# A change to a kernel

A Trainium2 kernel in raw Bass. Each change is traced through the code before it is run; then its result is given, and at the end why.

## The inputs

The reference program's inputs, by name, type and shape:

~~~text
x: float32 [16, 128, 128]
ctx_1024: float32 [16, 128, 128]
L0_attn_Wq: float32 [128, 128]
L0_attn_Wk: float32 [128, 128]
L0_attn_Wv: float32 [128, 128]
L0_xattn_Wq: float32 [128, 128]
L0_xattn_bq: float32 [128]
L0_xattn_Wk: float32 [128, 128]
L0_xattn_bk: float32 [128]
L0_xattn_Wv: float32 [128, 128]
L0_xattn_bv: float32 [128]
L0_xattn_Wo: float32 [128, 128]
L0_xattn_bo: float32 [128]
L0_ffn_router_w: float32 [8, 128]
L0_ffn_expert_weights: float32 [8, 128, 128]
~~~

## The kernel

This version passes the check below. Parts that the changes do not touch are left out, as marked.

~~~python
from contextlib import ExitStack
import numpy as np
import concourse.bass as bass
from concourse import mybir
from concourse.alu_op_type import AluOpType as ALU
ACT = mybir.ActivationFunctionType
AX = mybir.AxisListType
F32 = mybir.dt.float32
BF16 = mybir.dt.bfloat16
B, N, C = 16, 128, 128
H, D = 16, 8
E = 8
GB = 4
NG = B // GB
TW = GB * N
HALF = H // 2
TERMS = 6
SLOTS = 8
# ... lines 19 to 25 stand in the diff
        self.i, self.c, self.per = i, c, per
    def __add__(self, k):
        return Step(self.i, self.c + k, self.per)
    def count(self, per=1, more=0):
        static = per * self.c + more
        return static if self.i is None else self.i * (per * self.per) + static
    def turn(self, per=1, more=0):
        static = per * (self.c // 4) + more
        return static if self.i is None else self.i * per + static
    def slot(self, n):
        return self.c % n
    def ring(self):
        group = self.c // 4
        return group % 2 if self.i is None else (self.i + group) % 2
def build(nc, x, ctx_in, wq1, wk1, wv1, wq2, bq2, wk2, bk2, wv2, bv2, wo2, bo2, router, experts,
          constants, out):
    with ExitStack() as stack:
        def sb(name, shape, dt=F32):
            return stack.enter_context(nc.sbuf_tensor(name, shape, dt))
        def sem(name):
            return stack.enter_context(nc.semaphore(name))
        ps01 = stack.enter_context(nc.psum_tensor("ps01", [128, 2, 512], F32))
        ps23 = stack.enter_context(nc.psum_tensor("ps23", [128, 2, 512], F32))
        ps4 = stack.enter_context(nc.psum_tensor("ps4", [128, 512], F32))
        ps5 = stack.enter_context(nc.psum_tensor("ps5", [128, 512], F32))
        ps6 = stack.enter_context(nc.psum_tensor("ps6", [128, 512], F32))
        ps7 = stack.enter_context(nc.psum_tensor("ps7", [128, 512], F32))
        constants_s = sb("constants_s", [128, 5, 128])
        ident_s, order_s, rotate_s, cos_s, sin_s = (constants_s[:, n, :] for n in range(5))
        ident_b = sb("ident_b", [128, 128], BF16)
        raw = sb("raw", [128, 7, 128])
        wt = sb("wt", [128, 9, 128])
        Q1, RQ1, K1, RK1, V1, Q2, K2, V2, O2 = range(9)
        bqk_raw, bqk = sb("bqk_raw", [128, 2]), sb("bqk", [128, 2])
        brow = sb("brow", [1, 2, 128])
        bvo = sb("bvo", [128, 2, 128])
# ... lines 62 to 64 left out
        zero_rows = sb("zero_rows", [128, B * N], BF16)
# ... lines 66 to 68 left out
        zeros = sb("zeros", [128, HALF * D])
        hid = sb("hid", [128, B, C])
        context = sb("context", [128, B, C])
        stats = sb("stats", [128, B, 6])
# ... lines 73 to 85 stand in the diff
        smax = [sb(f"smax{q}", [128, 2, HALF]) for q in range(2)]
        shift = [sb(f"shift{q}", [128, 2, 2, HALF], BF16) for q in range(2)]
        shift_t = [sb(f"shift_t{q}", [4 * HALF, N], BF16) for q in range(2)]
        probs = [sb(f"probs{q}", [128, 2, 2, 4, N]) for q in range(2)]
# ... lines 90 to 97 left out
        g_l, g_p, g_w, g_q, g_r = (sb(f"g_{n}", [128, B, E]) for n in "lpwqr")
        g_first = [sb(f"g_first{k}", [128, B, E]) for k in range(2)]
        g_s = sb("g_s", [128, 7, B])
        xe = [sb(f"xe{q}", [128, N]) for q in range(2)]
# ... lines 102 to 108 stand in the diff
            sem(n) for n in ("pool_const", "dve_const", "kst_zero", "w_ps", "w_sb", "fill_out"))
        x_stats = sem("x_stats")
        ln_step = {k: sem(f"ln_step_{k}") for k in (SELF, CROSS, FFN)}
        rstd_done = {k: sem(f"rstd_done_{k}") for k in (SELF, CROSS, FFN)}
        PROJECT = ("xh_done",
                   "x_ps",
                   "x_sb",
                   "proj",
                   "q_read", "k_read",
# ... lines 118 to 123 stand in the diff
                  "vpad_done", "pv",
                  "ot_sb", "ot_ps",
# ... lines 126 to 133 stand in the diff
         f_xe, f_y, f_acc, f_term, f_terms, f_sums, f_result, f_out) = (
            sem(f"ffn_{n}") for n in ("xh", "x_ps", "x_sb", "logits", "exp", "link", "gate",
                                      "xe", "y", "acc", "term", "terms", "sums", "result", "out"))
        def need(eng, s, value):
            if not (isinstance(value, int) and value <= 0):
                eng.wait_ge(s, value)
        def groups(eng, body):
            body(Step(None, 0, 1), True)
            with eng.Fori(1, NG - 1) as i:
                body(Step(i, 0, 1), True)
            body(Step(None, NG - 1, 1), False)
# ... lines 145 to 162 left out
        def of_group(t, g):
            return t[:, bass.ds(g.count(GB), GB)]
        def batches(ap):
            return ap.rearrange("p (b n) -> p b n", b=GB)
        def part_of(o, n, g):
            return part[o][:, n, bass.ds(g.count(TW), TW)]
        block = stack.enter_context(nc.Block())
        @block.sync
        def _(sp):
            sp.dma_start(constants_s[:, :, :], constants.rearrange("k r c -> r k c")).then_inc(const_in, 16)
            for n, w in enumerate((wq1, wk1, wv1, wq2, wk2, wv2, wo2)):
                sp.dma_start(raw[:, n, :], w).then_inc(self_weights_in if n < 3 else weights_in, 16)
            for n, v in enumerate((bq2, bk2)):
                sp.dma_start(bqk_raw[:, n:n + 1], v.rearrange("(c a) -> c a", a=1)).then_inc(weights_in, 16)
            for n, v in enumerate((bv2, bo2)):
                sp.dma_start(brow[:, n, :], v.rearrange("(a c) -> a c", a=1)).then_inc(weights_in, 16)
            sp.dma_start(router_raw[:, :], router).then_inc(weights_in, 16)
            sp.dma_start(context[:, :, :], ctx_in.rearrange("b n c -> n b c")).then_inc(ctx_in_done, 16)
# ... lines 181 to 187 stand in the diff
                             minus_ones[:, :].unsqueeze(1).broadcast_to([2, 2, HALF * TW])).then_inc(fill_out, 16)
# ... lines 189 to 198 stand in the diff
            def attend(ph):
                def load(b):
# ... lines 201 to 213 stand in the diff
                    b = t + 1
                    if live(b):
# ... lines 216 to 233 stand in the diff
            for g in range(NG):
                own = slice(GB * g, GB * (g + 1))
                sp.wait_ge(f_result, GB * (g + 1))
                sp.dma_start(out[own].rearrange("b n c -> n b c"), hid[:, own, :]).then_inc(f_out, 16)
            sp.wait_ge(f_out, 16 * NG)
        @block.tensor
        def _(pe):
            pe.wait_ge(const_in, 16)
            pe.wait_ge(self_weights_in, 16 * 3)
            for n, (src, order) in enumerate(((0, order_s), (0, rotate_s), (1, order_s), (1, rotate_s), (2, ident_s))):
                last = pe.matmul(ps01[:, n // 4, 128 * (n % 4):128 * (n % 4) + 128], raw[:, src, :], order, start=True, stop=True)
            last.then_inc(w_ps, 1)
            pe.wait_ge(w_sb, 1)
            def prepare_weights():
                pe.wait_ge(weights_in, 16 * 9)
                pe.wait_ge(dve_const, 2)
                for n, order in enumerate((order_s, order_s, ident_s, ident_s)):
                    pe.matmul(ps6[:, 128 * n:128 * n + 128], raw[:, 3 + n, :], order, start=True, stop=True)
                pe.matmul(ps7[:, 0:2], order_s, bqk_raw[:, :], start=True, stop=True)
                pe.matmul(ps7[:, 8:8 + E], router_raw[:, :], ident_s[0:E, 0:E], start=True, stop=True)
# ... lines 254 to 289 stand in the diff
                        if b.slot(2) == 0:
                            pe.wait_ge(stack_in[ph, b.slot(4) // 2], b.turn(48, 48))
                    need(pe, S[ph, "max_done"], b.count(4, 2 * u + a - 1))
                    for p in range(4 * u, 4 * u + 4):
                        last = pe.matmul(ps01[:, a, N * (p % 4):N * (p % 4) + N], qst[:, q, p, own], kst[:, q, a, p, own],
                                         start=True, stop=True)
                    last.then_inc(S[ph, "s_ps"], 1)
                def shifted(b, u, a):
                    q, own = b.ring(), slice(N * b.slot(4), N * b.slot(4) + N)
                    if u == 0 and a == 0:
                        pe.wait_ge(shift_in[ph, b.slot(4)], b.turn(16, 16))
                    need(pe, S[ph, "exp_done"], b.count(4, 2 * u + a - 1))
                    for p in range(4 * u, 4 * u + 4):
                        last = pe.matmul(ps23[:, a, N * (p % 4):N * (p % 4) + N], kst[:, q, a, p, own], qst[:, q, p, own],
                                         start=True, stop=True)
                    last.then_inc(S[ph, "r_ps"], 1)
                def weigh(b, r):
# ... lines 307 to 310 left out
                    for s in range(2):
                        for j in range(4):
                            p = 2 * j + s
                            last = pe.matmul(ps4[32 * j:32 * j + 32, N * r:N * r + N], vpad[b.slot(2)][:, 4 * r + j, s, :],
# ... lines 315 to 318 left out
                def step(t):
# ... lines 320 to 333 left out
                    if live(b):
                        pe.wait_ge(S[ph, "ot_sb"], b.count(1, 1))
                        need(pe, S[ph, "att_done"], b.count(1))
                        for r in range(2):
                            last = pe.transpose(ps6[:, N * r:N * r + N], ot[b.slot(2)][:, r, :], ident_s)
# ... lines 339 to 354 left out
                    if ph == CROSS and live(b):
                        pe.wait_ge(S[ph, "att_sb"], b.count(1, 1))
                        pe.matmul(ps7[:, N:N + C], att_t[b.slot(2)][:, :], wt[:, O2, :], start=True,
                                  stop=True).then_inc(S[ph, "y_ps"], 1)
                    if live(t + -1):
                        weigh(t + -1, 1)
# ... lines 361 to 367 stand in the diff
            def front(g):
                if g >= 1:
                    pe.wait_ge(f_xsb, g)
                    for b in range(GB * (g - 1), GB * g):
                        last = pe.matmul(ps01[:, 1, E * b:E * b + E], xt_all[:, b, :], router_t[:, :], start=True, stop=True)
                    if g == NG:
                        last.then_inc(f_logits, 1)
                if g < NG:
                    pe.wait_ge(f_xh, g + 1)
                    if g == 0:
                        pe.wait_ge(S[CROSS, "max_done"], 4 * B)
# ... lines 379 to 394 stand in the diff
                y = (ps23, ps01)[b.slot(2)]
                pe.wait_ge(f_xe, b.count(1, 1))
                if b.i is None and b.c == 1:
                    pe.wait_ge(f_link, 2)
                need(pe, f_acc, b.count(6, -6))
                need(pe, f_term, b.count(2, -2))
                for h, first in enumerate((0, 3, 6)):
                    bank = (y[:, 0], y[:, 1], (ps4, ps6)[b.slot(2)][:, :])[h]
                    count = (3, 3, 2)[h]
                    last = pe.matmul(bank[:, 0:count * C], xe[b.slot(2)][:, :],
                                     experts_s[:, first:first + count, :].rearrange("h e o -> h (e o)"), start=True, stop=True)
                last.then_inc(f_y, 1)
# ... lines 407 to 409 left out
        def _(act):
            act.dma_start(hid[:, 0:GB, :], x[0:GB].rearrange("b n c -> n b c")).then_inc(x_first, 16)
            act.dma_start(hid[:, GB:B, :], x[GB:B].rearrange("b n c -> n b c")).then_inc(x_in, 16)
            act.wait_ge(w_ps, 1)
            nc.scalar.copy(wt[:, 0:4, :].rearrange("i n o -> i (n o)"), ps01[:, 0])
            nc.scalar.copy(wt[:, 4, :], ps01[:, 1, 0:128]).then_inc(w_sb, 1)
            def copy_weights():
                act.wait_ge(w_ps, 2)
                nc.scalar.copy(wt[:, 5:9, :].rearrange("i n o -> i (n o)"), ps6[:, :])
                nc.scalar.copy(bqk[:, :], ps7[:, 0:2])
                nc.scalar.copy(router_t[:, :], ps7[:, 8:8 + E])
                nc.scalar.copy(bvo[:, :, :].rearrange("n a c -> n (a c)"), ps7[:, 128:384]).then_inc(w_sb, 1)
# ... lines 422 to 453 stand in the diff
                        act.wait_ge(S[ph, "r_ps"], b.count(4, 2 * u + a + 1))
                        if u == 0:
                            need(act, S[ph, "pv"], b.count(1, -1))
                        nc.scalar.activation(probs[b.slot(2)][:, u, a, :, :].rearrange("m p n -> m (p n)"), ps23[:, a, :],
                                             ACT.Exp, scale=D ** -0.5).then_inc(S[ph, "exp_done"], 1)
                def step(t):
                    b = t + 1
                    if live(b):
                        act.wait_ge(S[ph, "shift_ps"], b.count(1, 1))
                        old = b + -2
                        if live(old):
                            act.wait_ge(shift_in[ph, old.slot(4)], old.turn(16, 16))
                        nc.scalar.copy(shift_t[b.slot(2)][:, :], ps5[0:4 * HALF, 0:N // 2].bitcast(BF16)).then_inc(
                            S[ph, "shift_sb"], 1)
                    if live(t):
                        exponentials(t, 0)
                    b = t + -3
                    if ph == CROSS and live(b):
                        act.wait_ge(S[ph, "att_ps"], b.count(1, 1))
                        need(act, S[ph, "y_ps"], b.count(1, -1))
                        nc.scalar.copy(att_t[b.slot(2)][:, :], ps7[:, 0:N]).then_inc(S[ph, "att_sb"], 1)
                    if live(t):
                        exponentials(t, 1)
                    b = t + -1
                    if live(b):
                        act.wait_ge(S[ph, "pv"], b.count(1, 1))
                        need(act, S[ph, "ot_ps"], b.count(1, -1))
                        nc.scalar.copy(ot[b.slot(2)][:, :, :].rearrange("c r n -> c (r n)"), ps4[:, 0:2 * N]).then_inc(
                            S[ph, "ot_sb"], 1)
                    if ph == SELF and t.i is None and t.c == B + 1:
                        copy_inputs(CROSS, Step(None, 0, 1))
                    if ph == CROSS and t.i is None and t.c > B:
                        front(t.c - B - 1)
                steps(act, step)
            def front(g):
# ... lines 489 to 501 stand in the diff
            def copy_tile(b):
                need(act, f_y, b.count(1, -1))
                nc.scalar.copy(xe[b.slot(2)][:, :], xt_all[:, b.count(), :]).then_inc(f_xe, 1)
# ... lines 505 to 518 left out
        def _(dve):
# ... lines 520 to 524 left out
            def layernorm(done, k, first, end):
# ... lines 526 to 529 left out
                nc.vector.tensor_tensor(ln_c[:, own], stats[:, own, 2], stats[:, own, 5], ALU.add).then_inc(ln, 1)
                dve.wait_ge(ln, before + 3)
                nc.vector.tensor_scalar(mean[:, own], ln_a[:, own], 0.5, None, ALU.mult).then_inc(ln, 1)
                nc.vector.scalar_tensor_tensor(ln_d[:, own], ln_b[:, own], 0.25, ln_b[:, own], ALU.mult, ALU.mult).then_inc(ln, 1)
                dve.wait_ge(ln, before + 5)
                nc.vector.scalar_tensor_tensor(ln_e[:, own], ln_c[:, own], 1.0 / C, ln_d[:, own], ALU.mult, ALU.add).then_inc(ln, 1)
                dve.wait_ge(ln, before + 6)
                nc.vector.tensor_scalar(ln_f[:, own], ln_e[:, own], EPS, None, ALU.add).then_inc(ln, 1)
            def normalise(g, k, last_read, done):
                dve.wait_ge(rstd_done[k], g.count(1, 1))
                need(dve, last_read, g.count(1))
                for j in range(GB):
# ... lines 542 to 571 stand in the diff
                        need(dve, S[ph, "shift_done"], b.count(1, -1))
                    for a in range(2):
                        dve.wait_ge(S[ph, "s_ps"], b.count(4, 2 * u + a + 1))
# ... lines 575 to 577 left out
                def step(t):
# ... lines 579 to 594 left out
                    if ph == CROSS and live(b):
                        dve.wait_ge(S[ph, "y_ps"], b.count(1, 1))
                        dve.wait_ge(S[ph, "bias_done"], b.count(1, 1))
                        nc.vector.tensor_tensor(hid[:, b.count(), :], ps7[:, N:N + C], hid[:, b.count(), :],
                                                ALU.add).then_inc(S[ph, "hid_done"], 1)
                    b = t + (-3 if ph == SELF else -4)
                    if live(b):
                        dve.wait_ge(S[ph, "hid_done"], b.count(1, 1))
                        nc.vector.bn_stats(stats[:, b.count(), :], hid[:, b.count(), :]).then_inc(S[ph, "stat_done"], 1)
# ... lines 604 to 610 stand in the diff
                steps(dve, step)
            def front(g):
                dve.wait_ge(rstd_done[FFN], g + 1)
                if g >= 2:
# ... lines 615 to 621 stand in the diff
            take_stats(0, GB)
            layernorm(x_stats, SELF, 0, GB)
            dve.wait_ge(x_in, 16)
            take_stats(GB, 2 * GB)
            inputs(SELF, Step(None, 0, 1))
            take_stats(2 * GB, B)
            layernorm(x_stats, SELF, GB, B)
# ... lines 629 to 635 stand in the diff
            attend(CROSS)
            layernorm(S[CROSS, "stat_done"], FFN, B - GB, B)
            front(NG - 1)
# ... lines 639 to 696 left out
        def _(pool):
            nc.gpsimd.memset(minus_half[:, :], -0.5)
            nc.gpsimd.memset(minus_ones[:, :], -1.0)
            nc.gpsimd.memset(zero_rows[:, :], 0.0).then_inc(pool_const, 1)
            pool.wait_ge(pool_const, 1)
            def root(k, *of):
                for g in of:
# ... lines 704 to 727 stand in the diff
                        last.then_inc(S[ph, "vpad_done"], 1)
                    b = t + -2
                    if live(b):
                        row = hid[:, b.count(), :]
                        if ph == SELF:
                            pool.wait_ge(S[ph, "att_done"], b.count(1, 1))
                            nc.gpsimd.tensor_tensor(row, att[b.slot(2)][:, :, :].rearrange("n h d -> n (h d)"), row,
                                                    ALU.add).then_inc(S[ph, "hid_done"], 1)
                        else:
                            nc.gpsimd.tensor_tensor(row, bvo[:, 1, :], row, ALU.add).then_inc(S[ph, "bias_done"], 1)
                    b = t + 2
                    if live(b):
                        q = b.slot(2)
                        pool.wait_ge(S[ph, "max_done"], b.count(4, 4))
                        need(pool, S[ph, "shift_ps"], b.count(1, -1))
                        nc.gpsimd.tensor_tensor(shift[q][:, :, 0, :], smax[q][:, :, :],
                                                zeros[:, 0:H].rearrange("n (a p) -> n a p", a=2), ALU.add).then_inc(S[ph, "shift_hi"], 1)
                        pool.wait_ge(S[ph, "shift_hi"], b.count(1, 1))
                        nc.gpsimd.tensor_tensor(shift[q][:, :, 1, :], smax[q][:, :, :], shift[q][:, :, 0, :],
                                                ALU.subtract).then_inc(S[ph, "shift_done"], 1)
                    if ph == SELF and t.i is None and t.c == B - 1:
                        root(CROSS, 0)
                    if ph == CROSS and t.i is None and B - 1 <= t.c < B + NG - 2:
                        root(FFN, t.c - B + 1)
                steps(pool, step)
            def constants():
# ... lines 754 to 757 left out
                for e in range(E):
                    last = nc.gpsimd.memset(falling[:, e:e + 1], float(E - e))
                last.then_inc(pool_const, 1)
                pool.wait_ge(pool_const, 2)
                for q in range(2):
                    for s in range(2):
                        last = nc.gpsimd.memset(vpad[q][:, :, s, 2 * D * s + D:2 * D * s + 2 * D], 1.0)
                last.then_inc(pool_const, 1)
# ... lines 766 to 776 stand in the diff
                pool.wait_ge(f_term, b.count(2, 2))
                need(pool, f_result, b.count(1, -1))
                nc.gpsimd.tensor_tensor(terms[q][:, :], t0[:, :], t1[:, :], ALU.add).then_inc(f_terms, 1)
                pool.wait_ge(f_acc, b.count(6, 6))
                nc.gpsimd.tensor_tensor(sums[q][:, :], s0[:, :], s1[:, :], ALU.add).then_inc(f_sums, 1)
                pool.wait_ge(f_terms, b.count(1, 1))
                pool.wait_ge(f_sums, b.count(1, 1))
                nc.gpsimd.tensor_tensor(hid[:, b.count(), :], terms[q][:, :], sums[q][:, :], ALU.add).then_inc(f_result, 1)
# ... lines 785 to 818 left out
~~~

## The check

Each version is built for the chip and then run in the instruction-level simulator with its race detector on. The run must end, and the outputs must be finite and agree with the reference within bounds. A version can fail by a data race, a semaphore race, a deadlock, NaN or inf, wrong values, a read of memory that it has not written, or a refusal by the build. The simulator fills memory that was never written with NaN and refuses most reads of bytes that still belong to an earlier tile.

## Change 1, to the kernel above

~~~diff
--- before.py
+++ after.py
@@ -19,7 +19,8 @@
 ROWS = TERMS * D
 SHIFT_ROWS = slice(ROWS, ROWS + 4)
 STORED = B * N // 2
-SELF, CROSS, FFN = "self", "cross", "ffn"
+SELF, CONTEXT, CROSS, FFN = "self", "context", "cross", "ffn"
+Q, K, CONTEXT_K = range(3)
 EPS = 1e-5
 class Step:
     def __init__(self, i, c, per=4):
@@ -73,13 +74,13 @@
         mean, rstd = sb("mean", [128, B]), sb("rstd", [128, B])
         ln_a, ln_b, ln_c, ln_d, ln_e, ln_f = (sb(f"ln_{n}", [128, B]) for n in "abcdef")
         xh = sb("xh", [128, GB, C])
-        cg = sb("cg", [128, GB, C])
-        xt, ct = sb("xt", [128, TW]), sb("ct", [128, TW])
+        xg = sb("xg", [128, GB, C])
+        xt = sb("xt", [128, TW])
         rope_a = [sb(f"rope_a{o}", [128, TW]) for o in range(2)]
         rope_b = [sb(f"rope_b{o}", [128, TW]) for o in range(2)]
         full = [sb(f"full{o}", [128, TW]) for o in range(2)]
         rest = [sb(f"rest{o}", [128, TW]) for o in range(2)]
-        part = [sb(f"part{o}", [128, 3, B * N], BF16) for o in range(2)]
+        part = [sb(f"part{o}", [128, 3, B * N], BF16) for o in (Q, K, CONTEXT_K)]
         vall = sb("vall", [128, B, C])
         qst = sb("qst", [128, 2, HALF, TW], BF16)
         kst = sb("kst", [128, 2, 2, HALF, TW], BF16)
@@ -102,7 +103,7 @@
         term = [[sb(f"term{q}{h}", [128, C]) for h in range(2)] for q in range(2)]
         terms, sums = [sb(f"terms{q}", [128, C]) for q in range(2)], [sb(f"sums{q}", [128, C]) for q in range(2)]
         acc = [[sb(f"acc{q}{h}", [128, C]) for h in range(2)] for q in range(2)]
-        scratch = [nc.dram_tensor(f"scratch{o}", [2, SLOTS, 64, B * N], BF16).ap() for o in range(2)]
+        scratch = [nc.dram_tensor(f"scratch{o}", [2, SLOTS, 64, B * N], BF16).ap() for o in (Q, K, CONTEXT_K)]
         const_in, self_weights_in, weights_in, x_first, x_in, ctx_in_done, experts_in = (
             sem(n) for n in ("const_in", "self_weights_in", "weights_in", "x_first", "x_in", "ctx_in_done", "experts_in"))
         pool_const, dve_const, kst_zero, w_ps, w_sb, fill_out = (
@@ -118,6 +119,10 @@
                    "q_full", "k_full",
                    "part1", "rest", "part2", "part3",
                    "v_sb")
+        BIASED = ("xh_done", "x_ps", "x_sb", "proj",
+                  "full",
+                  "part1", "rest", "part2", "part3",
+                  "v_sb")
         ATTEND = ("s_ps", "max_done",
                   "shift_hi", "shift_done", "shift_ps", "shift_sb",
                   "r_ps", "exp_done",
@@ -126,8 +131,9 @@
                   "rsum_done", "att_done",
                   "att_ps", "att_sb", "y_ps", "bias_done",
                   "hid_done", "stat_done")
-        S = {(ph, n): sem(f"{ph}_{n}") for ph in (SELF, CROSS) for n in PROJECT + ATTEND}
-        parts_out = {(ph, r): sem(f"{ph}_parts_out{r}") for ph in (SELF, CROSS) for r in range(2)}
+        S = {(ph, n): sem(f"{ph}_{n}") for ph, names in ((SELF, PROJECT + ATTEND), (CONTEXT, BIASED[1:]), (CROSS, BIASED[:-1] + ATTEND))
+             for n in names}
+        parts_out = {(ph, r): sem(f"{ph}_parts_out{r}") for ph in (SELF, CONTEXT, CROSS) for r in range(2)}
         stack_in = {(ph, j): sem(f"{ph}_stack_in{j}") for ph in (SELF, CROSS) for j in range(2)}
         shift_in = {(ph, q): sem(f"{ph}_shift_in{q}") for ph in (SELF, CROSS) for q in range(4)}
         (f_xh, f_xps, f_xsb, f_logits, f_exp, f_link, f_gate,
@@ -181,7 +187,7 @@
             sp.dma_start(experts_s[:, :, :], experts.rearrange("e h o -> h e o")).then_inc(experts_in, 16)
             sp.wait_ge(pool_const, 1)
             for a in range(2):
-                sp.dma_start(scratch[0][a, TERMS:SLOTS].rearrange("t c n -> (t c) n"), zero_rows[:, :]).then_inc(fill_out, 16)
+                sp.dma_start(scratch[Q][a, TERMS:SLOTS].rearrange("t c n -> (t c) n"), zero_rows[:, :]).then_inc(fill_out, 16)
             sp.wait_ge(kst_zero, 3)
             for a in range(2):
                 sp.dma_start(kst[ROWS + 2 * a:ROWS + 2 * a + 2, :, a, :, :].rearrange("r q p n -> r q (p n)"),
@@ -189,10 +195,11 @@
             def store_parts(ph, r, o, a):
                 tokens = slice(r * STORED, (r + 1) * STORED)
                 if a == 0:
-                    sp.wait_ge(S[ph, "part2"], NG * r + NG - 1 + o)
-                    sp.wait_ge(S[ph, "part3"], NG * r + NG - 1 + o)
+                    count = NG * r + NG - 1 + o if ph == SELF else (r + 1) * NG // 2
+                    sp.wait_ge(S[ph, "part2"], count)
+                    sp.wait_ge(S[ph, "part3"], count)
                 for n, (first, count) in enumerate(((0, 3), (3, 2), (5, 1))):
-                    src = part[0][:, 0:count, tokens] if o == 0 else part[1][:, n:n + 1, tokens].broadcast_to(
+                    src = part[Q][:, 0:count, tokens] if o == Q else part[o][:, n:n + 1, tokens].broadcast_to(
                         [128, count, STORED])
                     sp.dma_start(scratch[o][a, first:first + count, :, tokens].rearrange("t c n -> c t n"),
                                  src[64 * a:64 * a + 64]).then_inc(parts_out[ph, r], 16)
@@ -201,13 +208,17 @@
                     tokens, own = bass.ds(b.count(N), 2 * N), slice(N * b.slot(4), N * b.slot(4) + 2 * N)
                     signal = stack_in[ph, b.slot(4) // 2]
                     sp.dma_start(qst[:, b.ring(), :, own],
-                                 scratch[0].rearrange("a t (d p) n -> (a t d) p n", d=D)[:, :, tokens]).then_inc(signal, 16)
+                                 scratch[Q].rearrange("a t (d p) n -> (a t d) p n", d=D)[:, :, tokens]).then_inc(signal, 16)
                     for a in range(2):
-                        src = scratch[1][a, 0:TERMS].rearrange("t (d p) n -> (t d) p n", d=D)
+                        src = scratch[K if ph == SELF else CONTEXT_K][a, 0:TERMS].rearrange("t (d p) n -> (t d) p n", d=D)
                         sp.dma_start(kst[64 * a:64 * a + ROWS, b.ring(), a, :, own], src[:, :, tokens]).then_inc(signal, 16)
-                sp.wait_ge(parts_out[ph, 0], 16 * 4 * 3)
+                stores = 4 * 3 if ph == SELF else 2 * 3
+                sp.wait_ge(parts_out[ph, 0], 16 * stores)
                 if ph == SELF:
                     sp.wait_ge(fill_out, 16 * 4)
+                else:
+                    for r in range(2):
+                        sp.wait_ge(parts_out[CONTEXT, r], 16 * 2 * 3)
                 load(Step(None, 0))
                 load(Step(None, 2))
                 def step(t):
@@ -216,18 +227,20 @@
                         sp.wait_ge(S[ph, "shift_sb"], b.count(1, 1))
                         sp.dma_start(qst[SHIFT_ROWS, b.ring(), :, N * b.slot(4):N * b.slot(4) + N], shift_t[b.slot(2)][:, :]).then_inc(
                             shift_in[ph, b.slot(4)], 16)
-                    if -1 <= t.c <= 2:
+                    if -1 <= t.c <= (2 if ph == SELF else 0):
                         store_parts(ph, 1, (t.c + 1) // 2, (t.c + 1) % 2)
+                    if ph == SELF and t.c in (4, 6, 8, 10):
+                        store_parts(CONTEXT, (t.c - 4) // 4, CONTEXT_K, (t.c - 4) // 2 % 2)
                     b = t + 5
                     if b.slot(2) == 0 and live(b):
                         if b.i is None and b.c == STORED // N:
-                            sp.wait_ge(parts_out[ph, 1], 16 * 4 * 3)
+                            sp.wait_ge(parts_out[ph, 1], 16 * stores)
                         need(sp, S[ph, "r_ps"], t.count(4, -4))
                         load(b)
                 for c in range(-2, B):
                     step(Step(None, c))
             for ph in (SELF, CROSS):
-                for o in range(2):
+                for o in (Q, K) if ph == SELF else (Q,):
                     for a in range(2):
                         store_parts(ph, 0, o, a)
                 attend(ph)
@@ -254,36 +267,48 @@
                 pe.matmul(ps7[:, 128:384], ones_row[:, :], brow[:, :, :].rearrange("a b c -> a (b c)"),
                           start=True, stop=True).then_inc(w_ps, 1)
             def turn(ph, g):
-                pe.wait_ge(S[ph, "xh_done"], g.count(1, 1))
+                if ph != CONTEXT:
+                    pe.wait_ge(S[ph, "xh_done"], g.count(1, 1))
                 need(pe, S[ph, "x_sb"], g.count(1))
                 for j in range(GB):
-                    last = pe.transpose(ps5[:, N * j:N * j + N], xh[:, j, :], ident_s)
-                    if ph == CROSS:
-                        last = pe.transpose(ps7[:, N * j:N * j + N], cg[:, j, :], ident_s)
+                    last = pe.transpose(ps5[:, N * j:N * j + N],
+                                        context[:, g.count(GB, j), :] if ph == CONTEXT else xh[:, j, :], ident_s)
                 last.then_inc(S[ph, "x_ps"], 1)
-            def project(ph, g, more):
-                w_q, w_k, w_v = (Q1, K1, V1) if ph == SELF else (Q2, K2, V2)
-                src = xt if ph == SELF else ct
-                pe.wait_ge(S[ph, "x_sb"], g.count(1, 1))
-                need(pe, S[ph, "q_read"], g.count(1))
-                last = pe.matmul(ps01[:, 0], wt[:, w_q, :], xt[:, :], start=True, stop=True)
-                if ph == SELF:
-                    last = pe.matmul(ps01[:, 1], wt[:, RQ1, :], xt[:, :], start=True, stop=True)
-                last.then_inc(S[ph, "proj"], 1)
-                need(pe, S[ph, "k_read"], g.count(1))
-                last = pe.matmul(ps23[:, 0], wt[:, w_k, :], src[:, :], start=True, stop=True)
-                if ph == SELF:
-                    last = pe.matmul(ps23[:, 1], wt[:, RK1, :], src[:, :], start=True, stop=True)
-                last.then_inc(S[ph, "proj"], 1)
-                need(pe, S[ph, "v_sb"], g.count(1))
+            def values(w_v, signal):
                 for j in range(GB):
-                    last = pe.matmul(ps4[:, C * j:C * j + C], src[:, N * j:N * j + N], wt[:, w_v, :], start=True, stop=True)
-                last.then_inc(S[ph, "proj"], 1)
+                    last = pe.matmul(ps4[:, C * j:C * j + C], xt[:, N * j:N * j + N], wt[:, w_v, :], start=True, stop=True)
+                last.then_inc(signal, 1)
+            def project_self(g, more):
+                pe.wait_ge(S[SELF, "x_sb"], g.count(1, 1))
+                for ps, read, w, w_rotated in ((ps01, "q_read", Q1, RQ1), (ps23, "k_read", K1, RK1)):
+                    need(pe, S[SELF, read], g.count(1))
+                    pe.matmul(ps[:, 0], wt[:, w, :], xt[:, :], start=True, stop=True)
+                    pe.matmul(ps[:, 1], wt[:, w_rotated, :], xt[:, :], start=True, stop=True).then_inc(S[SELF, "proj"], 1)
+                need(pe, S[SELF, "v_sb"], g.count(1))
+                values(V1, S[SELF, "proj"])
                 if more:
-                    turn(ph, g + 1)
+                    turn(SELF, g + 1)
+            def project_context(g):
+                pe.wait_ge(S[CONTEXT, "x_sb"], g.count(1, 1))
+                if g.c == 0:
+                    pe.wait_ge(S[SELF, "k_read"], NG)
+                    pe.wait_ge(S[SELF, "v_sb"], NG)
+                need(pe, S[CONTEXT, "full"], g.count(1))
+                need(pe, S[CONTEXT, "part1"], g.count(1))
+                pe.matmul(ps23[:, 0], wt[:, K2, :], xt[:, :], start=True, stop=True).then_inc(S[CONTEXT, "proj"], 1)
+                need(pe, S[CONTEXT, "v_sb"], g.count(1))
+                values(V2, S[CONTEXT, "proj"])
+            def project_cross(g, more):
+                pe.wait_ge(S[CROSS, "x_sb"], g.count(1, 1))
+                need(pe, S[CROSS, "full"], g.count(1))
+                need(pe, S[CROSS, "part1"], g.count(1))
+                pe.matmul(ps01[:, 0], wt[:, Q2, :], xt[:, :], start=True, stop=True).then_inc(S[CROSS, "proj"], 1)
+                if more:
+                    turn(CROSS, g + 1)
             def attend(ph):
-                for read in ("q_read", "k_read", "v_sb"):
-                    pe.wait_ge(S[ph, read], NG)
+                for read in (((SELF, "q_read"), (CONTEXT, "full"), (CONTEXT, "part1"), (CONTEXT, "v_sb")) if ph == SELF else
+                             ((CROSS, "full"), (CROSS, "part1"))):
+                    pe.wait_ge(S[read], NG)
                 def scores(b, u, a):
                     q, own = b.ring(), slice(N * b.slot(4), N * b.slot(4) + N)
                     if u == 0 and a == 0:
@@ -361,7 +386,6 @@
                 for c in range(-2, B + 4):
                     step(Step(None, c))
                     if ph == SELF and c == B + 1:
-                        pe.wait_ge(w_sb, 2)
                         turn(CROSS, Step(None, 0, 1))
                     if ph == CROSS and c > B:
                         front(c - B - 1)
@@ -379,16 +403,22 @@
                     if g >= 2:
                         pe.wait_ge(f_xsb, g - 1)
                     for j in range(GB):
-                        last = pe.transpose((ps5[:, :], ps01[:, 0])[g % 2][:, N * j:N * j + N], (xh, cg)[g % 2][:, j, :],
+                        last = pe.transpose((ps5[:, :], ps01[:, 0])[g % 2][:, N * j:N * j + N], (xh, xg)[g % 2][:, j, :],
                                             ident_s)
                     last.then_inc(f_xps, 1)
-            for ph in (SELF, CROSS):
-                if ph == SELF:
-                    turn(ph, Step(None, 0, 1))
-                groups(pe, lambda g, more: project(ph, g, more))
-                if ph == SELF:
-                    prepare_weights()
-                attend(ph)
+            turn(SELF, Step(None, 0, 1))
+            groups(pe, project_self)
+            prepare_weights()
+            pe.wait_ge(ctx_in_done, 16)
+            turn(CONTEXT, Step(None, 0, 1))
+            pe.wait_ge(w_sb, 2)
+            for g in range(NG):
+                project_context(Step(None, g, 1))
+                if g < NG - 1:
+                    turn(CONTEXT, Step(None, g + 1, 1))
+            attend(SELF)
+            groups(pe, project_cross)
+            attend(CROSS)
             for g in range(NG - 1, NG + 1):
                 front(g)
             def expert(b):
@@ -422,32 +452,29 @@
                 act.wait_ge(w_sb, 2)
             def copy_inputs(ph, g):
                 act.wait_ge(S[ph, "x_ps"], g.count(1, 1))
-                need(act, S[ph, "proj"], g.count(3))
-                last = nc.scalar.copy(xt[:, :], ps5[:, :])
-                if ph == CROSS:
-                    last = nc.scalar.copy(ct[:, :], ps7[:, :])
-                last.then_inc(S[ph, "x_sb"], 1)
+                need(act, S[ph, "proj"], g.count({SELF: 3, CONTEXT: 2, CROSS: 1}[ph]))
+                nc.scalar.copy(xt[:, :], ps5[:, :]).then_inc(S[ph, "x_sb"], 1)
+            def project_self(g, more):
+                for o, whole in ((Q, "q_full"), (K, "k_full")):
+                    act.wait_ge(S[SELF, whole], g.count(1, 1))
+                    nc.scalar.copy(part_of(o, 0, g), full[o][:, :]).then_inc(S[SELF, "part1"], 1)
+                    if o == Q:
+                        act.wait_ge(S[SELF, "proj"], g.count(3, 3))
+                        nc.scalar.copy(of_group(vall, g), batches(ps4[:, :])).then_inc(S[SELF, "v_sb"], 1)
+                        if more:
+                            copy_inputs(SELF, g + 1)
+                for o in (Q, K):
+                    act.wait_ge(S[SELF, "rest"], g.count(2, o + 1))
+                    nc.scalar.copy(part_of(o, 1, g), rest[o][:, :]).then_inc(S[SELF, "part2"], 1)
             def project(ph, g, more):
-                for o, (read, whole) in enumerate((("q_read", "q_full"), ("k_read", "k_full"))):
-                    if ph == CROSS:
-                        act.wait_ge(S[ph, "proj"], g.count(3, o + 1))
-                        need(act, S[ph, "rest"], g.count(2, o - 1))
-                        nc.scalar.activation(full[o][:, :], (ps01, ps23)[o][:, 0], ACT.Identity,
-                                             bias=bqk[:, o:o + 1]).then_inc(S[ph, read], 1)
-                        act.wait_ge(S[ph, read], g.count(1, 1))
-                    else:
-                        act.wait_ge(S[ph, whole], g.count(1, 1))
-                    nc.scalar.copy(part_of(o, 0, g), full[o][:, :]).then_inc(S[ph, "part1"], 1)
-                    if ph == SELF and o == 0:
-                        act.wait_ge(S[ph, "proj"], g.count(3, 3))
-                        nc.scalar.copy(of_group(vall, g), batches(ps4[:, :])).then_inc(S[ph, "v_sb"], 1)
-                        if more:
-                            copy_inputs(ph, g + 1)
-                if ph == CROSS and more:
+                o, ps, bias, per = (Q, ps01, 0, 1) if ph == CROSS else (CONTEXT_K, ps23, 1, 2)
+                act.wait_ge(S[ph, "proj"], g.count(per, 1))
+                nc.scalar.activation(part_of(o, 0, g), ps[:, 0], ACT.Identity, bias=bqk[:, bias:bias + 1]).then_inc(
+                    S[ph, "part1"], 1)
+                if more:
                     copy_inputs(ph, g + 1)
-                for o in range(2):
-                    act.wait_ge(S[ph, "rest"], g.count(2, o + 1))
-                    nc.scalar.copy(part_of(o, 1, g), rest[o][:, :]).then_inc(S[ph, "part2"], 1)
+                act.wait_ge(S[ph, "rest"], g.count(1, 1))
+                nc.scalar.copy(part_of(o, 1, g), rest[bias][:, :]).then_inc(S[ph, "part2"], 1)
             def attend(ph):
                 def exponentials(b, u):
                     for a in range(2):
@@ -489,13 +516,14 @@
                 act.wait_ge(f_xps, g + 1)
                 nc.scalar.copy(xt_all[:, GB * g:GB * (g + 1), :].rearrange("c b n -> c (b n)"),
                                (ps5[:, :], ps01[:, 0])[g % 2]).then_inc(f_xsb, 1)
-            for ph in (SELF, CROSS):
-                if ph == SELF:
-                    copy_inputs(ph, Step(None, 0, 1))
-                groups(act, lambda g, more: project(ph, g, more))
-                if ph == SELF:
-                    copy_weights()
-                attend(ph)
+            copy_inputs(SELF, Step(None, 0, 1))
+            groups(act, project_self)
+            copy_weights()
+            copy_inputs(CONTEXT, Step(None, 0, 1))
+            groups(act, lambda g, more: project(CONTEXT, g, more))
+            attend(SELF)
+            groups(act, lambda g, more: project(CROSS, g, more))
+            attend(CROSS)
             front(NG - 1)
             act.wait_ge(f_link, 2)
             nc.scalar.activation(g_p[:, :, :], g_l[:, :, :], ACT.Exp).then_inc(f_exp, 1)
@@ -542,30 +570,33 @@
                     b = g.count(GB, j)
                     last = nc.vector.tensor_scalar(xh[:, j, :], hid[:, b, :], mean[:, bass.ds(b, 1)], rstd[:, bass.ds(b, 1)],
                                                    ALU.subtract, ALU.mult)
-                if done is not None:
-                    last.then_inc(done, 1)
+                last.then_inc(done, 1)
             def inputs(ph, g):
-                normalise(g, ph, S[ph, "x_ps"], S[ph, "xh_done"] if ph == SELF else None)
-                if ph == CROSS:
-                    nc.vector.tensor_copy(cg[:, :, :], of_group(context, g)).then_inc(S[ph, "xh_done"], 1)
+                normalise(g, ph, S[ph, "x_ps"], S[ph, "xh_done"])
             def project(ph, g, more):
+                if ph == CROSS and more:
+                    inputs(CROSS, g + 1)
+                ps, n, per = (ps01, 0, 1) if ph == CROSS else (ps23, 1, 2)
+                dve.wait_ge(S[ph, "proj"], g.count(per, 1))
+                need(dve, S[ph, "rest"], g.count(1))
+                nc.vector.tensor_scalar(full[n][:, :], ps[:, 0], bqk[:, n:n + 1], None, ALU.add).then_inc(S[ph, "full"], 1)
+                if ph == CONTEXT:
+                    dve.wait_ge(S[ph, "proj"], g.count(2, 2))
+                    nc.vector.tensor_tensor(of_group(context, g), batches(ps4[:, :]), bvo[:, 0:1, :].broadcast_to([128, GB, C]),
+                                            ALU.add).then_inc(S[ph, "v_sb"], 1)
+            def project_self(g, more):
                 if more:
-                    inputs(ph, g + 1)
-                if ph == CROSS:
-                    dve.wait_ge(S[ph, "proj"], g.count(3, 3))
-                    nc.vector.tensor_tensor(of_group(vall, g), batches(ps4[:, :]), bvo[:, 0:1, :].broadcast_to([128, GB, C]),
-                                            ALU.add).then_inc(S[ph, "v_sb"], 1)
-                    return
+                    inputs(SELF, g + 1)
                 cos_g = cos_s.unsqueeze(1).broadcast_to([128, GB, N])
                 sin_g = sin_s.unsqueeze(1).broadcast_to([128, GB, N])
                 for o, (ps, read, whole) in enumerate(((ps01, "q_read", "q_full"), (ps23, "k_read", "k_full"))):
-                    dve.wait_ge(S[ph, "proj"], g.count(3, o + 1))
-                    need(dve, S[ph, whole], g.count(1))
+                    dve.wait_ge(S[SELF, "proj"], g.count(3, o + 1))
+                    need(dve, S[SELF, whole], g.count(1))
                     nc.vector.tensor_tensor(batches(rope_a[o][:, :]), batches(ps[:, 0]), cos_g, ALU.mult)
-                    nc.vector.tensor_tensor(batches(rope_b[o][:, :]), batches(ps[:, 1]), sin_g, ALU.mult).then_inc(S[ph, read], 1)
-                    dve.wait_ge(S[ph, read], g.count(1, 1))
-                    need(dve, S[ph, "rest"], g.count(2, o - 1))
-                    nc.vector.tensor_tensor(full[o][:, :], rope_a[o][:, :], rope_b[o][:, :], ALU.add).then_inc(S[ph, whole], 1)
+                    nc.vector.tensor_tensor(batches(rope_b[o][:, :]), batches(ps[:, 1]), sin_g, ALU.mult).then_inc(S[SELF, read], 1)
+                    dve.wait_ge(S[SELF, read], g.count(1, 1))
+                    need(dve, S[SELF, "rest"], g.count(2, o - 1))
+                    nc.vector.tensor_tensor(full[o][:, :], rope_a[o][:, :], rope_b[o][:, :], ALU.add).then_inc(S[SELF, whole], 1)
             def attend(ph):
                 def maxima(b, u):
                     if u == 0:
@@ -604,7 +635,6 @@
                     if t.i is None and t.c == B - 1:
                         layernorm(S[ph, "stat_done"], CROSS if ph == SELF else FFN, 0, B - GB)
                     if ph == SELF and t.i is None and t.c == B:
-                        dve.wait_ge(ctx_in_done, 16)
                         inputs(CROSS, Step(None, 0, 1))
                     if ph == CROSS and t.i is None and B <= t.c < B + NG - 1:
                         front(t.c - B)
@@ -615,7 +645,7 @@
                     dve.wait_ge(f_xps, g - 1)
                 for j in range(GB):
                     b = GB * g + j
-                    last = nc.vector.tensor_scalar((xh, cg)[g % 2][:, j, :], hid[:, b, :], mean[:, b:b + 1], rstd[:, b:b + 1],
+                    last = nc.vector.tensor_scalar((xh, xg)[g % 2][:, j, :], hid[:, b, :], mean[:, b:b + 1], rstd[:, b:b + 1],
                                                    ALU.subtract, ALU.mult)
                 last.then_inc(f_xh, 1)
             dve.wait_ge(x_first, 16)
@@ -629,7 +659,9 @@
             dve.wait_ge(const_in, 16)
             nc.vector.tensor_copy(ident_b[:, :], ident_s).then_inc(dve_const, 1)
             nc.vector.memset(kst[:, 1, 0, :, :], 0.0).then_inc(kst_zero, 1)
-            groups(dve, lambda g, more: project(SELF, g, more))
+            groups(dve, project_self)
+            dve.wait_ge(S[SELF, "rest"], 2 * NG)
+            groups(dve, lambda g, more: project(CONTEXT, g, more))
             attend(SELF)
             layernorm(S[SELF, "stat_done"], CROSS, B - GB, B)
             groups(dve, lambda g, more: project(CROSS, g, more))
@@ -704,24 +736,37 @@
                     own = slice(GB * g, GB * (g + 1))
                     pool.wait_ge(ln_step[k], 14 if g >= (1 if k == SELF else NG - 1) else 7)
                     nc.gpsimd.tensor_tensor(rstd[:, own], ln_f[:, own], minus_half[:, own], ALU.pow).then_inc(rstd_done[k], 1)
+            def project_self(g, more):
+                for o in (Q, K):
+                    pool.wait_ge(S[SELF, "part1"], g.count(2, o + 1))
+                    need(pool, S[SELF, "part2"], g.count(2, o - 1))
+                    need(pool, S[SELF, "part3"], g.count(2, o - 1))
+                    nc.gpsimd.tensor_tensor(rest[o][:, :], full[o][:, :], part_of(o, 0, g), ALU.subtract).then_inc(
+                        S[SELF, "rest"], 1)
+                for o in (Q, K):
+                    pool.wait_ge(S[SELF, "part2"], g.count(2, o + 1))
+                    pool.wait_ge(S[SELF, "rest"], g.count(2, o + 1))
+                    nc.gpsimd.tensor_tensor(part_of(o, 2, g), rest[o][:, :], part_of(o, 1, g), ALU.subtract).then_inc(
+                        S[SELF, "part3"], 1)
             def project(ph, g):
-                for o in range(2):
-                    pool.wait_ge(S[ph, "part1"], g.count(2, o + 1))
-                    need(pool, S[ph, "part2"], g.count(2, o - 1))
-                    need(pool, S[ph, "part3"], g.count(2, o - 1))
-                    nc.gpsimd.tensor_tensor(rest[o][:, :], full[o][:, :], part_of(o, 0, g), ALU.subtract).then_inc(S[ph, "rest"], 1)
-                for o in range(2):
-                    pool.wait_ge(S[ph, "part2"], g.count(2, o + 1))
-                    pool.wait_ge(S[ph, "rest"], g.count(2, o + 1))
-                    nc.gpsimd.tensor_tensor(part_of(o, 2, g), rest[o][:, :], part_of(o, 1, g), ALU.subtract).then_inc(S[ph, "part3"], 1)
+                o, n = (Q, 0) if ph == CROSS else (CONTEXT_K, 1)
+                pool.wait_ge(S[ph, "full"], g.count(1, 1))
+                pool.wait_ge(S[ph, "part1"], g.count(1, 1))
+                need(pool, S[ph, "part2"], g.count(1))
+                need(pool, S[ph, "part3"], g.count(1))
+                nc.gpsimd.tensor_tensor(rest[n][:, :], full[n][:, :], part_of(o, 0, g), ALU.subtract).then_inc(S[ph, "rest"], 1)
+                pool.wait_ge(S[ph, "part2"], g.count(1, 1))
+                pool.wait_ge(S[ph, "rest"], g.count(1, 1))
+                nc.gpsimd.tensor_tensor(part_of(o, 2, g), rest[n][:, :], part_of(o, 1, g), ALU.subtract).then_inc(
+                    S[ph, "part3"], 1)
             def attend(ph):
-                pool.wait_ge(S[ph, "v_sb"], NG)
+                pool.wait_ge(S[SELF if ph == SELF else CONTEXT, "v_sb"], NG)
                 pool.wait_ge(S[ph, "xh_done"], NG)
                 def step(t):
                     b = t
                     if live(b):
                         need(pool, S[ph, "pv"], b.count(1, -1))
-                        values = vall[:, b.count(), :].rearrange("m (j s d) -> m j s d", s=2, d=D)
+                        values = (vall if ph == SELF else context)[:, b.count(), :].rearrange("m (j s d) -> m j s d", s=2, d=D)
                         for s in range(2):
                             last = nc.gpsimd.tensor_tensor(vpad[b.slot(2)][:, :, s, 2 * D * s:2 * D * s + D], values[:, :, s, :],
                                                            zeros[:, :].rearrange("n (j d) -> n j d", j=HALF), ALU.add)
@@ -766,11 +811,14 @@
                 pool.wait_ge(pool_const, 3)
             root(SELF, *range(NG))
             constants()
-            for ph in (SELF, CROSS):
-                groups(pool, lambda g, more: project(ph, g))
-                attend(ph)
-                if ph == SELF:
-                    root(CROSS, *range(1, NG))
+            groups(pool, project_self)
+            for part_sem in ("part2", "part3"):
+                pool.wait_ge(S[SELF, part_sem], 2 * NG)
+            groups(pool, lambda g, more: project(CONTEXT, g))
+            attend(SELF)
+            root(CROSS, *range(1, NG))
+            groups(pool, lambda g, more: project(CROSS, g))
+            attend(CROSS)
             root(FFN, NG - 1)
             def expert(b):
                 (s0, s1), (t0, t1), q = acc[b.slot(2)], term[b.slot(2)], b.slot(2)
~~~

### Trace

1. The hunks in order.
 - Names: CONTEXT, and Q, K, CONTEXT_K = 0, 1, 2.
 - SBUF: `cg` becomes `xg`, `ct` goes, `part` gains a third tensor, `scratch` a third DRAM tensor.
 - Semaphores: BIASED, S and `parts_out` gain CONTEXT; CROSS loses `q_read`, `k_read`, `q_full`, `k_full` and `v_sb`.
 - SP: `store_parts` counts, the kst source, `stores`, CONTEXT stores at t.c 4, 6, 8, 10.
 - PE: `turn`, three projections, `attend` waits, main order; ps01, ps23, ps4, ps5.
 - ACT: `copy_inputs`, `project_self`, a `project` reading PSUM straight into `part`.
 - DVE: `inputs`, a `project` writing `full`, value rows into `context`, `xg` in `front`.
 - Pool: `project_self`, `project`, values from `context`.

2. Space. `part` grows by 3·2048·2 = 12288 bytes per partition, `ct` returns 2048, so the net is +10240. The printed tensors up to `probs` come to about 168.6 KB (168592 bytes). Several allocations are left out, so the whole total cannot be formed; the consumers that are visible (experts, vpad, gates, terms) suggest about 32 KB more, under the roughly 208 KiB the Trainium skill's SBUF page gives. No refusal is visible.

3. Names. CONTEXT has `BIASED[1:]`, which drops only `xh_done`, and `turn` skips that wait for CONTEXT. CROSS has `BIASED[:-1]`, without `v_sb`; Pool uses `S[SELF if ph == SELF else CONTEXT, "v_sb"]`. Every key used exists. The semaphore dictionary grows by about five entries and `parts_out` by two.

4. Store counts. SELF still waits 4r+3+o. CONTEXT and CROSS raise `part2` once per group, and `(r + 1) * NG // 2` gives 2 and 4. CROSS stores r=1 at t.c=-1 (a=0) and t.c=0 (a=1): six DMAs, matching `16 * stores` = 96. CONTEXT at 4, 6, 8, 10 yields (r,a) = (0,0), (0,1), (1,0), (1,1). Each `parts_out[CONTEXT, r]` ends at 96, waited only at that total. Could the SP wait block SELF attention? The CONTEXT projection precedes attention on every compute engine and needs no later SP work, so no cycle forms.

5. Who writes `scratch[CONTEXT_K]` before kst reads it? Those stores cover TERMS = 6 slots for each half, and both `parts_out[CONTEXT, r]` waits stand before the first CROSS load. `scratch[Q]` slots 6 and 7 keep the zero fill.

6. xt and ps5. In `project_self`, ACT waits SELF `proj` 12 at the last group, after all reads of xt; only then may `copy_inputs(CONTEXT, 0)` write it. PE waited SELF `x_sb` 4 before `turn(CONTEXT, 0)` writes ps5. CONTEXT trips need `proj` 2g: 2, 4, 6. For CROSS trip 0, ACT has seen only CONTEXT `proj` 7, but its `x_ps` wait is on transposes that PE issues after waiting CONTEXT `v_sb` 4, which follows `proj` 8. That order closes it.

7. Weights and biases. PE issues `turn(CONTEXT, 0)`, then waits `w_sb` 2, then reads K2 and V2. ACT runs `copy_weights` before `copy_inputs(CONTEXT)`, so no cycle forms. DVE's first `bqk` read follows CONTEXT `proj` 1, hence `w_sb` 2. ACT itself ends its copy with `act.wait_ge(w_sb, 2)`.

8. Context rows. PE waits `ctx_in_done` before transposing. DVE overwrites group g only after `proj` 2g+2, behind that group's transposes on PE; `turn(CONTEXT, g+1)` reads another group. Pool reads the new values after `v_sb` 4.

9. full and rest. DVE waits SELF `rest` 8 before overwriting full[1], and `rest` followed `part1`, so ACT's old reads are covered too. Pool waits SELF `part2` and `part3` 8 before overwriting rest[1]. Within a phase, trip g needs `rest` g for full and `part2`, `part3` g for rest. CROSS uses index 0, covered by the same totals. The loop values at i=1 and i=2 have the same form.

10. xh and xg. The first CROSS normalise follows DVE's SELF `proj` 12; later trips wait CROSS `x_ps`. `front(1)` is the first user of `xg`, and `front(3)` waits `f_xps` 2.

11. PSUM projection. In CONTEXT trip 0, PE waits SELF `k_read` 4 and `v_sb` 4, writes ps23[:, 0] and raises `proj` to 1. ACT then does `act.wait_ge(S[ph, "proj"], g.count(per, 1))` = 1 and `nc.scalar.activation(part_of(o, 0, g), ps[:, 0], ...)`. DVE does `dve.wait_ge(S[ph, "proj"], g.count(per, 1))` = 1 and `nc.vector.tensor_scalar(full[n][:, :], ps[:, 0], ...)`. Both read the same 2 KiB bank on all four quadrants. Does anything order them?
 DVE's other wait is `rest` ≥ 0, skipped; ACT has no wait on `full`. At trip 1 `proj` 3 releases both, and DVE's `rest` 1 concerns the previous group; the last trip has `proj` 7 and `rest` 3. CROSS repeats it on ps01[:, 0] with `proj` 1, 2, 3, 4. PE's next write waits for both `full` and `part1`, which orders writes against readers but not reader against reader.

12. Does reader against reader count? The bytes do not change, so no ordinary read/write race exists. The Trainium skill's PSUM page, however, says two different engines on one bank and quadrant at once raise PSUM_COLLISION, ScalarE read with VectorE read included. The removed code had ACT alone read this bank, then copied `part` from `full`. The expert stage spreads eight experts 3, 3, 2 over three banks although four fit in one; its 6 `f_acc` and 2 `f_term` counts fit a split of readers by bank, though those reader lines are left out.

13. Remaining places. ps4 has DVE as sole CONTEXT reader, and PE waits `v_sb` g. SELF attention starts after SELF `q_read`, CONTEXT `full`, `part1` and `v_sb`, all at 4. CROSS attention waits its own `full` and `part1`. ACT's part1, `full` minus part1 and the later terms agree numerically: both apply the same bias.

14. Weighing. Deadlock, stale reads and key errors all close. The one open access is the pair of simultaneous reads of ps23[:, 0], met first in CONTEXT trip 0, then of ps01[:, 0]. The same `proj` increment releases both engines. The forecast is a PSUM bank conflict report; the doubt is whether the detector counts two reads, since otherwise the version should pass.

Verdict before the run: it fails with a data race (chance of passing: 40 in 100).

### Result

The version failed with a data race.

~~~text
PsumBankConflict: PSUM bank conflict (core 0): Activation READ(ps23) and the earlier DVE READ(ps23) both use PSUM bank 2, partitions 0-31, and nothing orders them: the earlier instruction is DVE instruction #75 and engine Activation is only synchronized with DVE instructions through #74.
Prior Instruction I-3895 : DVE TensorScalarPtr wait:S[context_proj]>=1 out=[dt.float32@full1_set:[[512, 128], [1, 512]]] in=[dt.float32@ps23_set:[[1024, 128], [1, 512]], dt.float32@bqk_set+1:[[2, 128], [1, 1]]] op0=AluOpType.add reverse0=False op1=AluOpType.bypass reverse1=False apply_transpose=False is_tensor_scalar_addr=False is_scalar_tensor_tensor=False is_tensor_tensor_scan=False negate_second_output=False  update:S[context_full]++1
Current Instruction I-2923 : ACT Activation wait:S[context_proj]>=1 out=[dt.bfloat16@part2_set:[[6144, 128], [1, 512]]] in=[dt.float32@ps23_set:[[1024, 128], [1, 512]], dt.float32@bqk_set+1:[[2, 128], [1, 1]], 1, 0] func=ActivationFunctionType.Identity  update:S[context_part1]++1
~~~

## Trying a fix

Step 11 found this fault: DVE #75 and the ACT activation I-2923 both wait only for `context_proj` 1 and read bank 2 of `ps23`. Step 12 named the rule. A repair must order the two readers, in CONTEXT on `ps23` and in CROSS on `ps01`; one wait in the shared DVE `project` does both.

~~~diff
--- before.py
+++ after.py
@@ -580,4 +580,5 @@
                 dve.wait_ge(S[ph, "proj"], g.count(per, 1))
                 need(dve, S[ph, "rest"], g.count(1))
+                dve.wait_ge(S[ph, "part1"], g.count(1, 1))
                 nc.vector.tensor_scalar(full[n][:, :], ps[:, 0], bqk[:, n:n + 1], None, ALU.add).then_inc(S[ph, "full"], 1)
                 if ph == CONTEXT:
~~~

ACT raises `part1` once per group when its PSUM read ends, so DVE starts its read of the same bank afterwards, in both phases and every trip. ACT's read of group g waits only for `proj`, and PE reaches that on results of earlier groups, so no cycle arises. Later `part1` increments come from the same engine after the counted ones. No space is added. The main risk is a second fault that this stop hid. Chance of passing: 85 in 100.

The patched version passed the check.

The run confirms that the one wait cures the reported conflict; the patched version was not run on a chip. CROSS gets the same wait but was not tested alone. The overlap of the two reads is given up. "A repair must order" is too strong: a single reader also serves. "On results of earlier groups" is false: PE also waits `x_sb` at `g.count(1, 1)`, group g's own copy, which ACT issues before that read.

## Why change 1 failed

The deciding rule is the Trainium skill's PSUM page, which the check enforces: two engines on one bank and quadrant need ordering, reads against reads included. Before the change ACT alone read the banks of the biased query and key projections, and `part` was copied from `full` in SBUF. A chip would be harmed if the reads overlap: that page reports an error and mostly wrong data for ScalarE and VectorE reads together.

The trace in hindsight. Steps 11 and 12 decided it and hold. One detail is false: step 10 speaks of DVE's SELF `proj` 12, but DVE's last SELF wait is `g.count(3, o + 1)` = 11; the conclusion holds, because PE issues the last SELF transposes of `xh` before it raises `proj` to 10. Recounted and holding: the +10240 bytes, five more entries in `S`, and `proj` values 1, 3, 5, 7 for CONTEXT and 1 to 4 for CROSS. Two remarks were guesses resting on left-out lines: step 2's further "about 32 KB", and step 12's reading of the 3, 3, 2 expert split. The first result settles step 14's doubt "whether the detector counts two reads": it does. The pass closes step 2's space doubt, and shows that the check reports no fault beyond the pairs on `ps23` and `ps01` that the one wait orders.

To carry over. When a change lets a second engine read a PSUM result directly, check that a wait orders the two readers of that bank and quadrant; one semaphore value that releases both does not order them, and if nothing else does, it is a conflict even though neither writes.
